# A change to a kernel

A Trainium2 kernel in raw Bass. Each change is traced through the code before it is run; then its result is given, and at the end why.

## The inputs

The reference program's inputs, by name, type and shape:

~~~text
x: float32 [8, 256, 128]
ctx_1024: float32 [8, 512, 128]
L0_attn_Wq: float32 [128, 128]
L0_attn_bq: float32 [128]
L0_attn_Wk: float32 [128, 128]
L0_attn_bk: float32 [128]
L0_attn_Wv: float32 [128, 128]
L0_attn_bv: float32 [128]
L0_attn_Wo: float32 [128, 128]
L0_attn_bo: float32 [128]
L0_xattn_Wq: float32 [128, 128]
L0_xattn_bq: float32 [128]
L0_xattn_Wk: float32 [128, 128]
L0_xattn_bk: float32 [128]
L0_xattn_Wv: float32 [128, 128]
L0_xattn_bv: float32 [128]
L0_xattn_Wo: float32 [128, 128]
L0_xattn_bo: float32 [128]
L0_ffn_router_w: float32 [8, 128]
L0_ffn_gate_w: float32 [8, 352, 128]
L0_ffn_up_w: float32 [8, 352, 128]
L0_ffn_down_w: float32 [8, 128, 352]
~~~

## The kernel

This version passes the check below. Parts that the changes do not touch are left out, as marked.

~~~python
from contextlib import ExitStack
import concourse.bass as bass
from concourse import mybir
F32 = mybir.dt.float32
F32R = mybir.dt.float32r
I32 = mybir.dt.int32
U32 = mybir.dt.uint32
ALU = mybir.AluOpType
ACT = mybir.ActivationFunctionType
AX = mybir.AxisListType
P = 128
LN_EPS = 1e-5
H, E = 16, 8
G, J = 4, 4
SCALE = 1.0 / float(E) ** 0.5
CEILING = 30.0
CH = 16
END = ("y2", "x2T", "lg")
PROJ = ("q2", "k2", "v2", "nq", "nk")
SELF = ("qk1", "v1", "s1", "p1T", "y1", "x1T")
SLOTS = {0: (("q2", "X"),), 1: (("k2", "Y"),), 2: (("qk1", "X"),), 3: (("v2", "Y"), ("worst", "Y")), 4: (("v1", "X"),),
         5: (("s1", "Y"),), 6: (("y2", "X"),), 7: (("p1T", "Y"),), 8: (("nq", "X"),), 9: (("y1", "Y"),), 10: (("nk", "X"),),
         11: (("x2T", "X"),), 12: (("lg", "X"),), 13: (("x1T", "Y"),)}
ORDER = tuple(s for n in range(CH) for s in SLOTS.get(n, ()))
BANK = dict(ORDER)
LOOP = (2, 6)
def parts(i, B):
    return ((END if 1 <= i <= B else ()) + (PROJ if 0 <= i + 1 < B else ()) + (SELF if 0 <= i + 2 < B else ())
            + (("worst",) if i == B else ()))
def fill_numbers(B):
    at, count = {}, {"X": 0, "Y": 0}
    for i in range(-2, B + 1):
        for step, bank in ORDER:
            if step in parts(i, B):
                count[bank] += 1
                at[step, i] = count[bank]
    return at
def wait_apart(eng, w, sem, count):
    if isinstance(count, int):
        eng.wait_ge(sem, count)
        return
    eng.compute_val(count)
    eng.wait_ge(w["sem"], w["n"])
    eng.wait_ge(sem, count)
def attention(nc, ctx, w, io):
    B, S, D = io["x"].shape
    SC = io["ctxT"].shape[1] // B
    QT, KT = S // P, SC // P
    x_t = io["x"].rearrange("b (t p) d -> b p t d", p=P)
    at = fill_numbers(B)
    lo, hi = LOOP
    def number(step, i, back=0):
        if isinstance(i, int):
            return at[step, i - back]
        first = at[step, lo - back]
        each = at[step, lo + 1] - at[step, lo]
        return first + each * (i - lo)
# ... lines 58 to 61 left out
    def x1T_of(b):
        return w["x1T"][:, bass.ds(b, 1)].rearrange("p b s -> p (b s)")
    def sb(name, shape, dt=F32):
        return ctx.enter_context(nc.sbuf_tensor(name, shape, dt))
    def sem(name):
        return ctx.enter_context(nc.semaphore(name))
# ... lines 68 to 70 left out
    qkT1 = sb("qkT1", [P, 2, S])
    v1 = sb("v1", [P, QT, D])
    negmax1 = sb("negmax1", [P, QT])
    shift1 = sb("shift1", [P, QT])
    p1 = sb("p1", [P, QT, S])
    sum1 = sb("sum1", [P, QT])
    rsum1 = sb("rsum1", [P, QT])
    p1T = sb("p1T", [P, QT, S])
    bv_cols = sb("bv_cols", [P, P])
    wvo = sb("wvo", [P, 2, D])
# ... lines 81 to 97 left out
    oS = sb("oS", [P, G, S])
    oT = sb("oT", [P, 2, S])
    rden = sb("rden", [P, S])
    aT = sb("aT", [P, S])
# ... lines 102 to 106 left out
    x2s = sb("x2s", [P, QT, D])
    x2T = sb("x2T", [P, S])
    half = sb("half", [P, QT])
    qd = nc.dram_tensor("q_parts", [2, P, S], F32).ap()
    kd = nc.dram_tensor("k_parts", [2, P, SC], F32).ap()
    od = nc.dram_tensor("outputs_and_sums", [2 * E, G, J, S], F32).ap()
    psS = ctx.enter_context(nc.psum_tensor("psS", [P, 2, J * S], F32))
    psO = ctx.enter_context(nc.psum_tensor("psO", [P, G, S], F32))
    psX = ctx.enter_context(nc.psum_tensor("psX", [P, 512], F32))
    psY = ctx.enter_context(nc.psum_tensor("psY", [P, 512], F32))
    ps = {"X": psX, "Y": psY}
    filled = {"X": sem("X_filled"), "Y": sem("Y_filled")}
    taken = {"X": sem("X_taken"), "Y": sem("Y_taken")}
    xT_in, xrow_in, ctx_in = sem("xT_in"), sem("xrow_in"), sem("ctx_in")
    xb_ready, rstd1_ready, x1b_ready, rstd2_ready, x2_stored = (
        sem(n) for n in ("xb_ready", "rstd1_ready", "x1b_ready", "rstd2_ready", "x2_stored"))
    negmax_ready, shift_ready, rsum_ready = sem("negmax_ready"), sem("shift_ready"), sem("rsum_ready")
    t1_ready, st1_ready, mv1_ready, ve1_ready, x1_ready = (
# ... lines 125 to 127 left out
    qhigh_ready, khigh_ready, rden_ready = sem("qhigh_ready"), sem("khigh_ready"), sem("rden_ready")
    o_out, att_in, aT_ready = sem("outputs_out"), sem("outputs_in"), sem("aT_ready")
    bv_ready, wvo_done, wvo_ready = sem("bv_cols_ready"), sem("wvo_done"), sem("wvo_ready")
    norms_ready, worst_ready, worst_all_ready = sem("norm_products_ready"), sem("worst_ready"), sem("worst_of_all_ready")
# ... lines 132 to 134 left out
    sq_ready, sk_ready = sem("sq_ready"), sem("sk_ready")
    heads_ready, vaug_cleared = sem("heads_ready"), sem("vaug_cleared")
    kd_in, qd_in, kst_in, qrep_in, qst_ready = (sem(n) for n in ("kd_in", "qd_in", "kst_in", "qrep_in", "qst_ready"))
    scores_done, probs_ready, pv_done, o_taken = (sem(n) for n in ("scores_done", "probs_ready", "pv_done", "o_taken"))
    block = ctx.enter_context(nc.Block())
    def rounds(eng, one):
        for i in range(-2, lo):
            one(i, i % 2, parts(i, B))
        with eng.Fori(0, (hi - lo) // 2) as r:
            for p in range(2):
                one(lo + p + 2 * r, p, parts(lo, B))
        for i in range(hi, B + 1):
            one(i, i % 2, parts(i, B))
    @block.sync
    def _(sp):
        for dst, src in w["first_loads"]:
            sp.dma_start(dst, src).then_inc(w["first_in"], 16)
        load_x = lambda b: sp.dma_start(xTb[:], io["xT"][:, bass.ds(b * S, S)]).then_inc(xT_in, 16)
        load_rows = lambda b: sp.dma_start(xrow[:], x_t[bass.ds(b, 1)].rearrange("b p t d -> p (b t) d")).then_inc(xrow_in, 16)
        load_ctx = lambda b: sp.dma_start(ctxb[:], io["ctxT"][:, bass.ds(b * SC, SC)]).then_inc(ctx_in, 16)
        load_x(0)
        load_rows(0)
        load_ctx(0)
        def one(i, p, steps):
            if "qk1" in steps and (not isinstance(i, int) or i > -2):
                sp.wait_ge(filled[BANK["v1"]], number("v1", i, 1))
                load_x(i + 2)
                sp.wait_ge(xb_ready, i + 2)
                load_rows(i + 2)
            if "y2" in steps:
                sp.wait_ge(o_taken, 2 * i)
                if not isinstance(i, int) or i > 1:
                    sp.wait_ge(att_in, 16 * (i - 1))
                for j in range(J):
                    sp.dma_start(od[:, :, j], oS[32 * j:32 * j + 2 * E]).then_inc(o_out, 16)
            if isinstance(i, int) and i == 0:
                sp.wait_ge(w["empty_ready"], 3)
                for dst, src in w["background"]:
                    sp.dma_start(dst, src).then_inc(w["background_in"], 16)
            if "k2" in steps:
                q = 1 - p
                for n in (number("k2", i), number("q2", i), 64 * (i + 1), 16 * (i + 2), CH * i, 64 * i, i - 1, number("v2", i)):
                    sp.compute_val(n)
                if not isinstance(i, int) or i >= 0:
                    sp.wait_ge(kst_in, 64 * (i + 1))
                    sp.wait_ge(qrep_in, 64 * (i + 1))
                sp.wait_ge(taken["X"], number("q2", i))
                sp.dma_start(qd.rearrange("c p s -> p c s"), qsplit[:].bitcast(F32)).then_inc(qd_in, 16)
                sp.wait_ge(taken["Y"], number("k2", i))
                sp.dma_start(kd.rearrange("c p s -> p c s"), ksplit[:].bitcast(F32)).then_inc(kd_in, 16)
                sp.wait_ge(qd_in, 16 * (i + 2))
                if not isinstance(i, int) or i >= 0:
                    sp.wait_ge(qst_ready, i + 1)
                for c in range(4):
                    sp.dma_start(qrep[32 * c:32 * c + 32],
                                 qd[c // 2].rearrange("(g r) s -> r g s", g=G)).then_inc(qrep_in, 16)
            if "y2" in steps:
                sp.wait_ge(o_out, 64 * i)
                if not isinstance(i, int) or i > 1:
                    sp.wait_ge(aT_ready, i - 1)
                sp.dma_start(oT[:], od.rearrange("(n e) g j s -> (e g j) n s", n=2)).then_inc(att_in, 16)
            if "k2" in steps:
                sp.wait_ge(kd_in, 16 * (i + 2))
                if not isinstance(i, int) or i >= 1:
                    sp.wait_ge(scores_done, CH * i)
                for c in range(4):
                    sp.dma_start(kst[32 * c:32 * c + 32, q].bitcast(F32),
                                 kd[c % 2].rearrange("(g r) s -> r g s", g=G)).then_inc(kst_in, 16)
                if not isinstance(i, int) or i + 2 < B:
                    sp.wait_ge(filled["Y"], number("v2", i))
                    load_ctx(i + 2)
        rounds(sp, one)
    @block.tensor
    def _(pe):
        def mm(out_, l, r, start=True, stop=True, **k):
            return nc.tensor.matmul(out_, l, r, start=start, stop=stop, **k)
        def step(name, i, p):
            bank = ps[BANK[name]]
            fill = number(name, i)
            if not isinstance(fill, int) or fill > 1:
                pe.wait_ge(taken[BANK[name]], fill - 1)
            if name == "qk1":
                pe.wait_ge(xT_in, 16 * (i + 3))
                mm(bank[:, 0:S], w["wq1"], xTb[:])
                last = mm(bank[:, S:2 * S], w["wk1"], xTb[:])
            elif name == "v1":
                if isinstance(i, int) and i == -2:
                    pe.wait_ge(w["sem"], w["n"])
                    mm(psO[:, 0, 0:D], w["wv1T"], w["wo1"])
# ... lines 224 to 226 left out
                for n in range(QT):
                    last = mm(bank[:, n * D:(n + 1) * D], xTb[:, n * P:(n + 1) * P], wvo[:, 0])
            elif name == "s1":
                pe.wait_ge(taken[BANK["qk1"]], number("qk1", i))
                for n in range(QT):
                    last = mm(bank[:, n * S:(n + 1) * S], qkT1[:, 0, n * P:(n + 1) * P], qkT1[:, 1, :])
            elif name == "p1T":
                for kt in range(QT):
                    for n in range(QT):
                        last = nc.tensor.transpose(bank[:, kt * S + n * P:kt * S + (n + 1) * P],
                                                   p1[:, n, kt * P:(kt + 1) * P], w["ident"])
            elif name == "y1":
                pe.wait_ge(taken[BANK["v1"]], number("v1", i))
                for n in range(QT):
                    for kt in range(QT):
                        last = mm(bank[:, n * D:(n + 1) * D], p1T[:, kt, n * P:(n + 1) * P], v1[:, kt, :], start=kt == 0, stop=kt == QT - 1)
            elif name == "x1T":
                pe.wait_ge(x1_ready, i + 3)
                for n in range(QT):
                    last = nc.tensor.transpose(bank[:, n * P:(n + 1) * P], x1[:, n, :], w["ident"])
            elif name == "q2":
                pe.wait_ge(taken[BANK["x1T"]], number("x1T", i, 1))
                last = mm(bank[:, 0:S], w["wq2"][:], x1T_of(i + 1))
            elif name == "k2":
                pe.wait_ge(ctx_in, 16 * (i + 2))
                last = mm(bank[:], w["wk2"][:], ctxb[:])
            elif name == "v2":
                for n in range(KT):
                    last = mm(bank[:, n * D:(n + 1) * D], ctxb[:, n * P:(n + 1) * P], w["wv2"][:])
            elif name == "nq":
                if isinstance(i, int) and i == -1:
                    pe.wait_ge(heads_ready, 1)
                pe.wait_ge(sq_ready, i + 2)
                last = mm(bank[:, 0:S], w["heads"][:], sq[:])
            elif name == "nk":
                pe.wait_ge(sk_ready, i + 2)
                last = mm(bank[:], w["heads"][:], sk[:])
            elif name == "y2":
                pe.wait_ge(aT_ready, i)
                for n in range(QT):
                    last = mm(bank[:, n * D:(n + 1) * D], aT[:, n * P:(n + 1) * P], w["wo2"][:])
            elif name == "x2T":
                pe.wait_ge(x2_ready, i)
                for n in range(QT):
# ... lines 271 to 274 left out
            else:
                pe.wait_ge(taken["X"], number("x2T", i))
                for n in range(QT):
                    last = mm(bank[:, 8 * n:8 * n + 8], x2T[:, n * P:(n + 1) * P], w["router"][:])
            last.then_inc(filled[BANK[name]], 1)
        def scores(i, p, c):
            g, kt = c // KT, c % KT
            if c == 0:
                pe.wait_ge(kst_in, 64 * (i + 1))
                pe.wait_ge(qst_ready, i + 1)
            if c >= 2 or not isinstance(i, int) or i > 0:
                pe.wait_ge(probs_ready, CH * i + c - 1)
            for jj in range(J // 2):
                last = mm(psS[:, c % 2, jj * 2 * S:(jj + 1) * 2 * S], kst[:, p, g, kt * P:(kt + 1) * P],
                          qst[:, p, g, 2 * jj:2 * jj + 2, :])
            last.then_inc(scores_done, 1)
        def times_v(i, p, c):
            g, kt = c // KT, c % KT
            if c % 8 == 0 and (not isinstance(i, int) or i > 0):
                pe.wait_ge(o_taken, 2 * i - 1 + c // 8)
            pe.wait_ge(probs_ready, CH * i + c + 1)
            for j in range(J):
                last = mm(psO[32 * j:32 * j + 32, g, :], vaug[:, p, kt, G * g + j, :], p2[:, c % NP2, j * S:(j + 1) * S],
                          start=kt == 0, stop=kt == KT - 1, tile_position=(0, 32 * j), skip_group_check=True)
            last.then_inc(pv_done, 1)
        def one(i, p, steps):
            cross = not isinstance(i, int) or 0 <= i < B
            for c in range(CH):
                if cross and c + 1 < CH:
                    scores(i, p, c + 1)
                if cross and c == CH - 1 and "k2" in steps:
                    scores(i + 1, 1 - p, 0)
                for name, _ in SLOTS.get(c, ()):
                    if name in steps:
                        step(name, i, p)
                if cross:
                    times_v(i, p, c)
            if isinstance(i, int) and i == -1:
                pe.wait_ge(vaug_cleared, 2)
                scores(0, 0, 0)
# ... lines 315 to 317 left out
    def _(act):
        def one(i, p, steps):
            cross = not isinstance(i, int) or 0 <= i < B
            for c in range(CH):
                if cross:
                    act.wait_ge(scores_done, CH * i + c + 1)
                    if c >= NP2 or not isinstance(i, int) or i > 0:
                        act.wait_ge(pv_done, CH * i + c + 1 - NP2)
                    nc.scalar.activation(p2[:, c % NP2, :], psS[:, c % 2, :], ACT.Exp, scale=SCALE,
                                         bias=-CEILING).then_inc(probs_ready, 1)
                if c == 3 and "qk1" in steps:
                    bank = ps[BANK["qk1"]]
                    act.wait_ge(filled[BANK["qk1"]], number("qk1", i))
                    nc.scalar.activation(qkT1[:, 0, :], bank[:, 0:S], ACT.Identity, bias=w["bcol"][:, 0:1])
                    nc.scalar.activation(qkT1[:, 1, :], bank[:, S:2 * S], ACT.Identity,
                                         bias=w["bcol"][:, 1:2]).then_inc(taken[BANK["qk1"]], 1)
                    if isinstance(i, int) and i == -2:
                        act.wait_ge(wvo_done, 1)
                        nc.scalar.activation(wvo[:].rearrange("p n d -> p (n d)"), psO[:, 0, 0:2 * D], ACT.Identity).then_inc(wvo_ready, 1)
                if c == 6 and "s1" in steps:
                    act.wait_ge(shift_ready, i + 3)
                    for n in range(QT):
                        last = nc.scalar.activation(p1[:, n, :], psY[:, n * S:(n + 1) * S], ACT.Exp, scale=SCALE,
                                                    bias=shift1[:, n:n + 1], accum_out=sum1[:, n:n + 1])
                    last.then_inc(taken["Y"], 1)
# ... lines 343 to 347 left out
    def _(dve):
        V = nc.vector
        def read(name, i):
            dve.wait_ge(filled[BANK[name]], number(name, i))
            return ps[BANK[name]]
        def took(name, ins):
            ins.then_inc(taken[BANK[name]], 1)
        def split(name, i, dst, n, bias, high_ready):
            bank = read(name, i)
            V.tensor_scalar(dst[:, 0, :], bank[:, 0:n], bias, None, ALU.add).then_inc(high_ready, 1)
            dve.wait_ge(high_ready, i + 2)
            took(name, V.scalar_tensor_tensor(dst[:, 1, :], bank[:, 0:n], bias, dst[:, 0, :].bitcast(F32),
                                              ALU.add, ALU.subtract))
        def statistics(src, src_ready, st, st_ready, mv, mv_ready, ve, ve_ready, count):
            dve.wait_ge(src_ready, count)
            for n in range(QT):
                last = V.bn_stats(st[:, n, :], src[:, n, :])
            last.then_inc(st_ready, 1)
            wait_apart(dve, w, st_ready, count)
            for n in range(QT):
                last = V.bn_aggr(mv[:, n, :], st[:, n, :])
            last.then_inc(mv_ready, 1)
            dve.wait_ge(mv_ready, count)
            V.tensor_scalar(ve[:], mv[:, :, 1], LN_EPS, None, ALU.add).then_inc(ve_ready, 1)
        def outputs(half, count):
            dve.wait_ge(pv_done, count)
            V.tensor_copy(oS[:, 2 * half:2 * half + 2], psO[:, 2 * half:2 * half + 2]).then_inc(o_taken, 1)
        def step(name, i, p):
# ... lines 376 to 395 left out
            elif name == "y2":
# ... lines 397 to 401 left out
                statistics(t2, t2_ready, st2, st2_ready, mv2, mv2_ready, ve2, ve2_ready, i)
            elif name == "s1":
                bank = read(name, i)
                V.tensor_reduce(negmax1[:], bank[:].rearrange("p (t k) -> p t k", t=QT), AX.X, ALU.max,
                                negate=True).then_inc(negmax_ready, 1)
                dve.wait_ge(negmax_ready, i + 3)
                V.tensor_scalar(shift1[:], negmax1[:], SCALE, None, ALU.mult).then_inc(shift_ready, 1)
            elif name == "nq":
                took(name, V.tensor_reduce(w["qnorm"][:, bass.ds(i + 1, 1)], read(name, i)[:, 0:S], AX.X, ALU.max))
            elif name == "nk":
                took(name, V.tensor_reduce(w["knorm"][:, bass.ds(i + 1, 1)], read(name, i)[:], AX.X, ALU.max))
            elif name == "p1T":
                bank = read(name, i)
                V.reciprocal(rsum1[:], sum1[:]).then_inc(rsum_ready, 1)
                took(name, V.tensor_copy(p1T[:].rearrange("p t d -> p (t d)"), bank[:]))
            elif name == "x2T":
                took(name, V.tensor_copy(x2T[:], read(name, i)[:, 0:S]))
            elif name == "y1":
                bank = read(name, i)
                dve.wait_ge(xb_ready, i + 3)
                dve.wait_ge(rsum_ready, i + 3)
                for n in range(QT):
# ... lines 424 to 426 left out
                dve.wait_ge(t1_ready, i + 3)
                dve.sem_inc(taken[BANK[name]], 1)
                statistics(t1, t1_ready, st1, st1_ready, mv1, mv1_ready, ve1, ve1_ready, i + 3)
            elif name == "worst":
                bank = read(name, i)
                V.tensor_reduce(worst_all[:], bank[0:1, 0:P], AX.X, ALU.max).then_inc(worst_all_ready, 1)
                dve.wait_ge(worst_all_ready, 1)
                dve.sem_inc(taken[BANK[name]], 1)
                V.tensor_scalar(w["unbounded"][:], worst_all[:], 0.98 * (CEILING / SCALE) ** 2, 0.0,
                                ALU.is_le, ALU.is_equal).then_inc(w["decided"], 1)
            elif name == "lg":
                took(name, V.tensor_copy(w["logits"][:, bass.ds(QT * (i - 1), QT), :],
                                         read(name, i)[:, 0:8 * QT].rearrange("p (t e) -> p t e", t=QT)))
            elif name == "x1T":
                dve.wait_ge(rstd1_ready, i + 3)
                if not isinstance(i, int) or i > -2:
                    dve.wait_ge(x1b_ready, i + 2)
                for n in range(QT):
# ... lines 445 to 447 left out
        def x1b_of(b):
            return w["x1b"][:, bass.ds(b, 1)].rearrange("p b t d -> p (b t) d")
        def one(i, p, steps):
            cross = not isinstance(i, int) or 0 <= i < B
            if not isinstance(i, int) or i >= 1:
                outputs(1, CH * i)
            if isinstance(i, int) and i == B:
                V.tensor_tensor(prod[:], w["qnorm"][:], w["knorm"][:], ALU.mult).then_inc(norms_ready, 1)
                dve.wait_ge(norms_ready, 1)
                V.tensor_reduce(worst[:], prod[:], AX.X, ALU.max).then_inc(worst_ready, 1)
            for c in range(CH):
                for name, _ in SLOTS.get(c, ()):
                    if name in steps and name != "qk1":
                        step(name, i, p)
                if c == 5 and "y2" in steps:
                    dve.wait_ge(att_in, 16 * i)
                    V.reciprocal(rden[:], oT[:, 1]).then_inc(rden_ready, 1)
                    dve.wait_ge(rden_ready, i)
                    V.tensor_tensor(aT[:], oT[:, 0], rden[:], ALU.mult).then_inc(aT_ready, 1)
                if c == 8 and "y2" in steps:
                    dve.wait_ge(rstd2_ready, i)
                    if not isinstance(i, int) or i >= 2:
                        dve.wait_ge(x2_stored, i - 1)
                    for n in range(QT):
                        last = V.tensor_scalar(x2s[:, n, :], t2[:, n, :], mv2[:, n, 0:1], rstd2[:, n:n + 1], ALU.subtract, ALU.mult)
                    last.then_inc(x2_ready, 1)
                if c == 9 and cross:
                    if not isinstance(i, int) or i >= 1:
                        dve.wait_ge(o_out, 64 * i)
                    outputs(0, CH * i + 8)
        dve.wait_ge(w["sem"], w["n"])
        dve.wait_ge(w["first_in"], 16 * len(w["first_loads"]))
        V.tensor_scalar(bv_cols[:], w["route_consts"]["ones"], w["bcol"][:, 4:5], None, ALU.mult).then_inc(bv_ready, 1)
        V.tensor_copy(w["heads"][:], w["same_head"]).then_inc(heads_ready, 1)
        rounds(dve, one)
    @block.gpsimd
    def _(pool):
        Q = nc.gpsimd
        def one(i, p, steps):
            if "qk1" in steps:
                pool.wait_ge(xrow_in, 16 * (i + 3))
                if not isinstance(i, int) or i > -2:
                    pool.wait_ge(t1_ready, i + 2)
                Q.tensor_tensor(xb[:], xrow[:], w["bo1"][:].unsqueeze(1).broadcast_to([P, QT, D]), ALU.add).then_inc(xb_ready, 1)
            if "k2" in steps:
                if not isinstance(i, int) or i >= 0:
                    pool.wait_ge(filled["X"], number("nk", i, 1))
                pool.wait_ge(khigh_ready, i + 2)
                Q.tensor_tensor(sk[:], ksplit[:, 0, :].bitcast(F32), ksplit[:, 0, :].bitcast(F32), ALU.mult).then_inc(sk_ready, 1)
                pool.wait_ge(qhigh_ready, i + 2)
                Q.tensor_tensor(sq[:], qsplit[:, 0, :].bitcast(F32), qsplit[:, 0, :].bitcast(F32), ALU.mult).then_inc(sq_ready, 1)
            if "y2" in steps:
                pool.wait_ge(ve2_ready, i)
                Q.tensor_tensor(rstd2[:], ve2[:], half[:], ALU.pow).then_inc(rstd2_ready, 1)
            if "k2" in steps:
                pool.wait_ge(qrep_in, 64 * (i + 2))
                if not isinstance(i, int) or i >= 1:
                    wait_apart(pool, w, scores_done, CH * i)
                for j in range(J):
                    last = Q.tensor_scalar(qst[:, 1 - p, :, j, :], qrep[:], w["place"][:, j:j + 1], 1.0, ALU.mult, ALU.mult)
                last.then_inc(qst_ready, 1)
            if "y2" in steps:
                pool.wait_ge(x2_ready, i)
                Q.tensor_copy(w["x2"][:, bass.ds(QT * (i - 1), QT), 0:D], x2s[:]).then_inc(x2_stored, 1)
            if "qk1" in steps:
                pool.wait_ge(ve1_ready, i + 3)
                Q.tensor_tensor(rstd1[:], ve1[:], half[:], ALU.pow).then_inc(rstd1_ready, 1)
                pool.wait_ge(x1_ready, i + 3)
                Q.tensor_tensor(x1b_of(i + 2), x1[:], w["bo2"][:].unsqueeze(1).broadcast_to([P, QT, D]), ALU.add).then_inc(x1b_ready, 1)
        def x1b_of(b):
            return w["x1b"][:, bass.ds(b, 1)].rearrange("p b t d -> p (b t) d")
# ... lines 519 to 523 left out
        Q.iota(w["x2"][:, :, D:D + 4].bitcast(I32), [[P, B * QT], [0, 4]], base=0, channel_multiplier=1).then_inc(w["empty_ready"], 1)
        pool.wait_ge(w["sem"], w["n"])
        rounds(pool, one)
        pool.wait_ge(x2_stored, B)
def exact_attention(nc, ctx, w, io):
    B, S, D = io["x"].shape
    SC = io["ctxT"].shape[1] // B
    QT, KT = S // P, SC // P
    CHUNKS, MAXIMA = G * KT, H * QT
    def sb(name, shape, dt=F32):
        return ctx.enter_context(nc.sbuf_tensor(name, shape, dt))
    def sem(name):
        return ctx.enter_context(nc.semaphore("e_" + name))
# ... lines 537 to 554 left out
    x2s = sb("e_x2s", [P, QT, D])
    x2T = sb("e_x2T", [P, S])
    half = sb("e_half", [P, QT])
    qd = nc.dram_tensor("e_q_parts", [2, P, S], F32).ap()
    kd = nc.dram_tensor("e_k_parts", [2, P, SC], F32).ap()
    md = nc.dram_tensor("e_m_parts", [H, 2, S], F32).ap()
    psS = ctx.enter_context(nc.psum_tensor("e_psS", [P, 2, J * S], F32))
    psO = ctx.enter_context(nc.psum_tensor("e_psO", [P, G, S], F32))
    psX = ctx.enter_context(nc.psum_tensor("e_psX", [P, 512], F32))
    psY = ctx.enter_context(nc.psum_tensor("e_psY", [P, 512], F32))
    cleared, vaug_cleared, start = sem("cleared"), sem("vaug_cleared"), sem("batch_may_start")
    names = ("q2", "k2", "v2", "mT", "T0", "T1", "aT", "y2", "x2T", "lg")
    done = {n: sem(n + "_done") for n in names}
    took = {n: sem(n + "_taken") for n in names}
# ... lines 569 to 574 left out
    CLEARED = 5
    def for_batches(eng, one, prepare=lambda: None):
        eng.wait_ge(w["decided"], 1)
        flag = eng.value_load(w["unbounded"][0:1, 0:1], min_val=0, max_val=1)
        with eng.If(flag > 0):
            prepare()
            with eng.Fori(0, B) as b:
                eng.wait_ge(start, b + CLEARED)
                one(b)
    block = ctx.enter_context(nc.Block())
    @block.sync
    def _(sp):
        def one(b):
            sp.dma_start(ctxb[:], io["ctxT"][:, bass.ds(b * SC, SC)]).then_inc(ctx_in, 16)
            sp.wait_ge(took["k2"], b + 1)
            sp.dma_start(kd.rearrange("c p s -> p c s"), ksplit[:].bitcast(F32)).then_inc(kd_in, 16)
            sp.wait_ge(took["q2"], b + 1)
            sp.dma_start(qd.rearrange("c p s -> p c s"), qsplit[:].bitcast(F32)).then_inc(qd_in, 16)
            sp.wait_ge(kd_in, 16 * (b + 1))
            for c, part in enumerate((0, 1, 0)):
                sp.dma_start(kst[32 * c:32 * c + 32].bitcast(F32), kd[part].rearrange("(g r) s -> r g s", g=G)).then_inc(kst_in, 16)
            sp.wait_ge(qd_in, 16 * (b + 1))
            for c, part in enumerate((0, 0, 1)):
                for j in range(J):
                    r = 32 * c + E * j
                    sp.dma_start(qst[r:r + E, :, j, :].bitcast(F32),
                                 qd[part].rearrange("(g r) s -> r g s", g=G)[E * j:E * j + E]).then_inc(qst_in, 16)
            sp.wait_ge(took["mT"], b + 1)
            sp.dma_start(md, msplit[:].bitcast(F32)).then_inc(md_in, 16)
            sp.wait_ge(md_in, 16 * (b + 1))
            for j in range(J):
                r = 96 + E * j
                sp.dma_start(qst[r:r + 2, :, j, :].bitcast(F32),
                             md[G * j:G * j + G].rearrange("g r s -> r g s")).then_inc(mst_in, 16)
        for_batches(sp, one)
    @block.tensor
    def _(pe):
        def mm(out_, l, r, start_=True, stop=True, **k):
            return nc.tensor.matmul(out_, l, r, start=start_, stop=stop, **k)
        def one(b):
            x1T_b = w["x1T"][:, bass.ds(b, 1)].rearrange("p b s -> p (b s)")
            pe.wait_ge(ctx_in, 16 * (b + 1))
            mm(psY[:], w["wk2"][:], ctxb[:]).then_inc(done["k2"], 1)
            mm(psX[:, 0:S], w["wq2"][:], x1T_b).then_inc(done["q2"], 1)
            pe.wait_ge(took["q2"], b + 1)
            for t in range(KT):
                last = mm(psX[:, t * D:(t + 1) * D], ctxb[:, t * P:(t + 1) * P], w["wv2"][:])
            last.then_inc(done["v2"], 1)
            pe.wait_ge(took["k2"], b + 1)
            pe.wait_ge(took["v2"], b + 1)
            pe.wait_ge(kst_in, 48 * (b + 1))
            pe.wait_ge(qst_in, 192 * (b + 1))
            for n in range(MAXIMA):
                g, j, t = n // (J * QT), n // QT % J, n % QT
                if n >= 2:
                    pe.wait_ge(max_taken, MAXIMA * b + n - 1)
                mm((psY, psX)[n % 2][:], qst[0:96, g, j, t * P:(t + 1) * P], kst[0:96, g, :]).then_inc(max_done, 1)
            pe.wait_ge(max_taken, MAXIMA * (b + 1))
            for t in range(QT):
                last = nc.tensor.transpose(psY[0:H, t * P:(t + 1) * P], m2[:, t].rearrange("p j g -> p (j g)"), w["ident"])
            last.then_inc(done["mT"], 1)
            pe.wait_ge(mst_in, 64 * (b + 1))
            for c in range(CHUNKS):
                g, kt = c // KT, c % KT
                if c >= 2:
                    pe.wait_ge(probs_ready, CHUNKS * b + c - 1)
                for jj in range(J // 2):
                    last = mm(psS[:, c % 2, jj * 2 * S:(jj + 1) * 2 * S], kst[:, g, kt * P:(kt + 1) * P], qst[:, g, 2 * jj:2 * jj + 2, :])
                last.then_inc(scores_done, 1)
                pe.wait_ge(probs_ready, CHUNKS * b + c + 1)
                for j in range(J):
                    last = mm(psO[32 * j:32 * j + 32, g, :], vaug[:, kt, G * g + j, :], p2[:, c % 2, j * S:(j + 1) * S],
                              start_=kt == 0, stop=kt == KT - 1, tile_position=(0, 32 * j), skip_group_check=True)
                last.then_inc(pv_done, 1)
            pe.wait_ge(o_taken, b + 1)
            for n, (name, bank) in enumerate((("T0", psX), ("T1", psY))):
                for g in range(G):
                    last = nc.tensor.transpose(bank[:, g * P:(g + 1) * P], oS[:, g, n * P:(n + 1) * P], w["ident"])
                last.then_inc(done[name], 1)
            pe.wait_ge(took["T1"], b + 1)
            for n in range(QT):
                last = nc.tensor.transpose(psX[:, n * P:(n + 1) * P], att[:, n].rearrange("p e h -> p (e h)"), w["ident"])
            last.then_inc(done["aT"], 1)
            pe.wait_ge(took["aT"], b + 1)
            for n in range(QT):
                last = mm(psY[:, n * D:(n + 1) * D], aT[:, n * P:(n + 1) * P], w["wo2"][:])
            last.then_inc(done["y2"], 1)
            pe.wait_ge(x2_ready, b + 1)
            for n in range(QT):
                last = nc.tensor.transpose(psX[:, n * P:(n + 1) * P], x2s[:, n, :], w["ident"])
            last.then_inc(done["x2T"], 1)
            pe.wait_ge(took["x2T"], b + 1)
            for n in range(QT):
                last = mm(psY[:, 8 * n:8 * n + 8], x2T[:, n * P:(n + 1) * P], w["router"][:])
            last.then_inc(done["lg"], 1)
        for_batches(pe, one)
    @block.scalar
    def _(act):
        def one(b):
            for c in range(CHUNKS):
                if c >= 2:
                    act.wait_ge(pv_done, CHUNKS * b + c - 1)
                act.wait_ge(scores_done, CHUNKS * b + c + 1)
                nc.scalar.activation(p2[:, c % 2, :], psS[:, c % 2, :], ACT.Exp, scale=SCALE).then_inc(probs_ready, 1)
        for_batches(act, one)
    @block.vector
    def _(dve):
        V = nc.vector
        def prepare():
            V.memset(kst[96:128].rearrange("p g s -> p (g s)").bitcast(F32), 1.0).then_inc(start, 1)
            V.memset(qst[:].rearrange("p g j s -> p (g j s)").bitcast(F32), 0.0).then_inc(start, 1)
        LINKS = 10
        def one(b):
            links = [0]
            def link(ins):
                links[0] += 1
                ins.then_inc(step_done, 1)
                wait_apart(dve, w, step_done, LINKS * b + links[0])
            def read(name, bank):
                dve.wait_ge(done[name], b + 1)
                return bank
            def split(name, dst, bank, n, bias):
                read(name, bank)
                link(V.tensor_scalar(dst[:, 0, :], bank[:, 0:n], bias, None, ALU.add))
                V.scalar_tensor_tensor(dst[:, 1, :], bank[:, 0:n], bias, dst[:, 0, :].bitcast(F32),
                                       ALU.add, ALU.subtract).then_inc(took[name], 1)
            split("k2", ksplit, psY, SC, w["bcol"][:, 3:4])
            split("q2", qsplit, psX, S, w["bcol"][:, 2:3])
            V.tensor_tensor(vaug[:, :, :, 0:E], read("v2", psX)[:].rearrange("p (t h e) -> p t h e", t=KT, h=H),
                            w["bv2"][:].rearrange("p (h e) -> p h e", h=H).unsqueeze(1).broadcast_to([P, KT, H, E]),
                            ALU.add).then_inc(took["v2"], 1)
            for n in range(MAXIMA):
                g, j, t = n // (J * QT), n // QT % J, n % QT
                dve.wait_ge(max_done, MAXIMA * b + n + 1)
                V.tensor_reduce(m2[:, t, j, g:g + 1], (psY, psX)[n % 2][:], AX.X, ALU.max).then_inc(max_taken, 1)
            read("mT", psY)
            link(V.tensor_scalar(msplit[:, 0, :], psY[0:H, 0:S], -1.0, None, ALU.mult))
            V.scalar_tensor_tensor(msplit[:, 1, :], psY[0:H, 0:S], -1.0, msplit[:, 0, :].bitcast(F32),
                                   ALU.mult, ALU.subtract).then_inc(took["mT"], 1)
            dve.wait_ge(pv_done, CHUNKS * (b + 1))
            V.tensor_copy(oS[:], psO[:]).then_inc(o_taken, 1)
            for n, (name, bank) in enumerate((("T0", psX), ("T1", psY))):
                T = read(name, bank)[:].rearrange("p (h c) -> p h c", c=32)
                link(V.reciprocal(rden[:, n, :], T[:, :, E]))
                V.tensor_tensor(att[:, n].rearrange("p e h -> p h e"), T[:, :, 0:E], rden[:, n, :].unsqueeze(2).broadcast_to([P, H, E]),
                                ALU.mult).then_inc(took[name], 1)
            V.tensor_copy(aT[:], read("aT", psX)[:, 0:S]).then_inc(took["aT"], 1)
            link(V.tensor_tensor(t2[:], read("y2", psY)[:, 0:QT * D].rearrange("p (t d) -> p t d", t=QT),
                                 w["x1b"][:, bass.ds(b, 1)].rearrange("p b t d -> p (b t) d"), ALU.add))
            for n in range(QT):
                last = V.bn_stats(st2[:, n, :], t2[:, n, :])
            link(last)
            for n in range(QT):
                last = V.bn_aggr(mv2[:, n, :], st2[:, n, :])
            link(last)
            V.tensor_scalar(ve2[:], mv2[:, :, 1], LN_EPS, None, ALU.add).then_inc(ve2_ready, 1)
            dve.wait_ge(rstd2_ready, b + 1)
            for n in range(QT):
                last = V.tensor_scalar(x2s[:, n, :], t2[:, n, :], mv2[:, n, 0:1], rstd2[:, n:n + 1], ALU.subtract, ALU.mult)
            last.then_inc(x2_ready, 1)
            dve.wait_ge(x2_ready, b + 1)
            link(V.tensor_copy(w["x2"][:, bass.ds(QT * b, QT), 0:D], x2s[:]))
            V.tensor_copy(x2T[:], read("x2T", psX)[:, 0:S]).then_inc(took["x2T"], 1)
            link(V.tensor_copy(w["logits"][:, bass.ds(QT * b, QT), :],
                               read("lg", psY)[:, 0:8 * QT].rearrange("p (t e) -> p t e", t=QT)))
            assert links[0] == LINKS
            dve.sem_inc(start, 1)
        for_batches(dve, one, prepare)
    @block.gpsimd
    def _(pool):
        Q = nc.gpsimd
        def prepare():
            Q.memset(vaug[:, :, :, E:32], 0.0).then_inc(vaug_cleared, 1)
            pool.wait_ge(vaug_cleared, 1)
            Q.memset(vaug[:, :, :, E:E + 1], 1.0).then_inc(start, 1)
            Q.memset(half[:], -0.5).then_inc(start, 2)
        def one(b):
            pool.wait_ge(ve2_ready, b + 1)
            Q.tensor_tensor(rstd2[:], ve2[:], half[:], ALU.pow).then_inc(rstd2_ready, 1)
        for_batches(pool, one, prepare)
def experts(nc, ctx, w, io):
    out = io["out"].rearrange("b s d -> (b s) d")
    NTOK, D = out.shape
    NT, NE, F = NTOK // P, w["logits"].shape[2], w["gu"].shape[2] // 2
    NS = w["slots"].shape[0] // P
    FC = w["down"].shape[2]
    tail = F - (FC - 1) * P
    def sb(name, shape, dt=F32):
        return ctx.enter_context(nc.sbuf_tensor(name, shape, dt))
    def sem(name):
        return ctx.enter_context(nc.semaphore(name))
# ... lines 766 to 772 left out
    before = sb("before", [P, NE, NT])
# ... lines 774 to 785 left out
    LEAD = 6
# ... lines 787 to 800 left out
    psX = ctx.enter_context(nc.psum_tensor("psXs", [P, 512], F32))
    psG = ctx.enter_context(nc.psum_tensor("psG", [P, 2, 512], F32))
    psU = ctx.enter_context(nc.psum_tensor("psU", [P, 2, 512], F32))
    psH = ctx.enter_context(nc.psum_tensor("psH", [P, 512], F32))
    psY = ctx.enter_context(nc.psum_tensor("psYs", [P, 2, 512], F32))
# ... lines 806 to 818 left out
    def pipeline(eng, one):
        loops = (NS - 1 - LEAD) // 2
        for s in range(LEAD):
            one(s, s % 2, s // 2)
        with eng.Fori(0, loops) as r:
            for p in range(2):
                one(LEAD + p + 2 * r, p, LEAD // 2 + r)
        for s in range(LEAD + 2 * loops, NS + 3):
            one(s, s % 2, s // 2)
    def inside(s, back):
        return not isinstance(s, int) or 0 <= s - back < NS
    def of(tiles, s):
        return tiles[:, bass.ds(s, 1)].rearrange("p s c -> p (s c)")
    @block.vector
    def _(dve):
        V = nc.vector
        steps = [0]
        def link(ins):
            steps[0] += 1
            ins.then_inc(routed, 1)
            dve.wait_ge(routed, steps[0])
        def by_expert(a):
            return a.unsqueeze(1).broadcast_to([P, NT, NE])
# ... lines 842 to 867 left out
        def one(s, p, h):
            if inside(s, 0):
                dve.wait_ge(silu_ready, s + 1)
                if inside(s, 2):
                    dve.wait_ge(hT_done, s - 1)
                V.tensor_tensor(hid[:, p, 0:F], silu[:, p, :], psU[:, p, 0:F], ALU.mult).then_inc(hid_ready, 1)
            if inside(s, 3):
                dve.wait_ge(rstd3_ready, s - 2)
                if inside(s, 5):
                    dve.wait_ge(stored[1 - p], 16 * (h - 2 + p))
                V.tensor_scalar(y3[:, 1 - p], t3[:, 1 - p], mv3[:, 1 - p, 0:1], rstd3[:, 1 - p:2 - p],
                                ALU.subtract, ALU.mult).then_inc(y3_ready, 1)
            if inside(s, 2):
                dve.wait_ge(y_done, s - 1)
                if isinstance(s, int) and s == 2:
                    dve.wait_ge(xs_in, 16)
                V.tensor_tensor(t3[:, p], psY[:, p, 0:D], of(xs, s - 2)[:, 0:D], ALU.add).then_inc(t3_ready, 1)
                dve.wait_ge(t3_ready, s - 1)
                V.bn_stats(st3[:, p], t3[:, p]).then_inc(st3_ready, 1)
                wait_apart(dve, w, st3_ready, s - 1)
                V.bn_aggr(mv3[:, p], st3[:, p]).then_inc(mv3_ready, 1)
                dve.wait_ge(mv3_ready, s - 1)
                V.tensor_scalar(ve3[:, p:p + 1], mv3[:, p, 1:2], LN_EPS, None, ALU.add).then_inc(ve3_ready, 1)
# ... lines 891 to 893 left out
        def mm(out_, l, r, start=True, stop=True):
            return nc.tensor.matmul(out_, l, r, start=start, stop=stop)
# ... lines 896 to 901 left out
        def turn(p, h):
            pe.wait_ge(x_turn_in[p], 16 * (h + 1))
            nc.tensor.transpose(psX[:, 0:P], x_turn[:, p, :], w["ident"]).then_inc(xT_done, 1)
        def one(s, p, h):
            if inside(s, 0):
                e = pe.value_load(expert[0:1, bass.ds(s, 1)], min_val=0, max_val=NE - 1)
                pe.wait_ge(xT_taken, s + 1)
                if inside(s, 2):
                    pe.wait_ge(hid_ready, s - 1)
                for n, bank in ((0, psG), (1, psU)):
                    last = mm(bank[:, p, 0:F], xsT[:, p, :], w["gu"][:, bass.ds(e, 1), n * F:(n + 1) * F].rearrange("k e n -> k (e n)"))
                last.then_inc(gu_done, 1)
            if inside(s, -1):
                turn(1 - p, h + p)
            if inside(s, 2):
                e = pe.value_load(expert[0:1, bass.ds(s - 2, 1)], min_val=0, max_val=NE - 1)
                pe.wait_ge(hT_taken, s - 1)
                if inside(s, 4):
                    pe.wait_ge(t3_ready, s - 3)
                for n in range(FC):
                    k = P if n < FC - 1 else tail
                    last = mm(psY[:, p, 0:D], hidT[0:k, p, n, :], w["down"][0:k, bass.ds(e, 1), n, :].rearrange("k e n -> k (e n)"),
                              start=n == 0, stop=n == FC - 1)
                last.then_inc(y_done, 1)
            if inside(s, 1):
                pe.wait_ge(hid_ready, s)
                if inside(s, 2):
                    pe.wait_ge(hT_taken, s - 1)
                for n in range(FC):
                    last = nc.tensor.transpose(psH[:, n * P:(n + 1) * P], hid[:, 1 - p, n * P:(n + 1) * P], w["ident"])
                last.then_inc(hT_done, 1)
# ... lines 933 to 937 left out
        def turned(s, p):
            act.wait_ge(xT_done, s + 1)
            if inside(s, 2):
                act.wait_ge(gu_done, s - 1)
            nc.scalar.activation(xsT[:, p, :], psX[:, 0:P], ACT.Identity).then_inc(xT_taken, 1)
        def one(s, p, h):
            if inside(s, 0):
                act.wait_ge(gu_done, s + 1)
                if inside(s, 2):
                    act.wait_ge(hid_ready, s - 1)
                nc.scalar.activation(silu[:, p, :], psG[:, p, 0:F], ACT.Silu).then_inc(silu_ready, 1)
            if inside(s, -1):
                turned(s + 1, 1 - p)
            if inside(s, 1):
                act.wait_ge(hT_done, s)
                if inside(s, 3):
                    act.wait_ge(y_done, s - 2)
                nc.scalar.activation(hidT[:, 1 - p].rearrange("p n t -> p (n t)"), psH[:, 0:FC * P], ACT.Identity).then_inc(hT_taken, 1)
# ... lines 956 to 958 left out
    def _(sp):
        sp.wait_ge(scattered, 16 * NT)
        def one(s, p, h):
            if inside(s, 0):
                if inside(s, 2):
                    sp.wait_ge(xT_done, s - 1)
                sp.dma_start(x_turn[:, p], of(tile_rows, s)[:, 0:D]).then_inc(x_turn_in[p], 16)
            if isinstance(s, int) and s == 1:
                sp.dma_start(xs[:], tile_rows).then_inc(xs_in, 16)
        pipeline(sp, one)
    @block.gpsimd
    def _(pool):
        nc.gpsimd.memset(half3[:], -0.5).then_inc(half_set, 1)
        pool.wait_ge(half_set, 1)
        pool.wait_ge(slot_ready, 1)
        pool.wait_ge(w["background_in"], 16 * len(w["background"]))
        for t in range(NT):
            nc.gpsimd.indirect_dma_start(out=w["slots"], out_offset=bass.IndirectOffsetOnAxis(ap=slot[:, t:t + 1], axis=0),
                                         in_=w["x2"][:, t, :], in_offset=None).then_inc(scattered, 16)
        def one(s, p, h):
            if inside(s, 2):
                pool.wait_ge(ve3_ready, s - 1)
                nc.gpsimd.tensor_tensor(rstd3[:, p:p + 1], ve3[:, p:p + 1], half3[:], ALU.pow).then_inc(rstd3_ready, 1)
            if inside(s, 3):
                Q = nc.gpsimd
                if inside(s, 5):
                    pool.wait_ge(stored[1 - p], 16 * (h - 2 + p))
                Q.tensor_copy(token[:, 1 - p:2 - p], of(xs, s - 3)[:, D:D + 1].bitcast(U32)).then_inc(token_ready, 1)
                wait_apart(pool, w, token_ready, s - 2)
                pool.wait_ge(y3_ready, s - 2)
                Q.indirect_dma_start(out=out, out_offset=bass.IndirectOffsetOnAxis(ap=token[:, 1 - p:2 - p], axis=0),
                                     in_=y3[:, 1 - p, :], in_offset=None, bounds_check=NTOK - 1,
                                     oob_is_err=False).then_inc(stored[1 - p], 16)
        pipeline(pool, one)
        for p in range(2):
            pool.wait_ge(stored[p], 16 * ((NS + 1 - p) // 2))
def decoder_layer(nc, x, xT, ctxT, first_weights, weights, bias_rows, gate_up, down, out):
    B, S, D = x.shape
    NT = B * S // P
    NE, F = down.shape[0], down.shape[1]
    NS = NT + NE - 1
    io = {"x": x, "xT": xT, "ctxT": ctxT, "out": out}
    with ExitStack() as whole:
        def sb(name, shape, dt=F32):
            return whole.enter_context(nc.sbuf_tensor(name, shape, dt))
        w = {"heads": sb("heads", [P, P], F32R)}
        route = {}
        def columns(tile, parts_):
            at = 0
            for into, name, n in parts_:
                into[name] = tile[:, at:at + n]
                at += n
            assert at == tile.shape[1]
# ... lines 1012 to 1022 left out
        w["x1T"] = sb("x1T", [P, B, S])
# ... lines 1024 to 1028 left out
        w["slots"] = nc.dram_tensor("slots", [NS * P, D + 4], F32).ap()
# ... lines 1030 to 1034 left out
        w["decided"] = whole.enter_context(nc.semaphore("decided"))
        w["first_in"] = whole.enter_context(nc.semaphore("first_weights_in"))
# ... lines 1037 to 1041 left out
        w["sem"] = whole.enter_context(nc.semaphore("weights_in"))
        w["background_in"] = whole.enter_context(nc.semaphore("background_in"))
        w["empty_ready"] = whole.enter_context(nc.semaphore("empty_ready"))
# ... lines 1045 to 1050 left out
def _laid_out(x, ctx_1024, **inputs):
    import numpy as np
    plain = np.ascontiguousarray
    B, S, D = x.shape
    NE, F, _ = inputs["L0_ffn_gate_w"].shape
    NT = B * S // P
    out = {"x": plain(x), "xT": plain(x.reshape(B * S, D).T), "ctxT": plain(ctx_1024.reshape(-1, D).T)}
    W = lambda layer, n: inputs[f"L0_{layer}_W{n}"]
# ... lines 1059 to 1068 left out
    out["weights"] = np.concatenate(
# ... lines 1070 to 1072 left out
        + f32(p[:, None] // E == p[None, :] // E,
# ... lines 1074 to 1076 left out
              np.tile(np.arange(NE * NT) % NT != 0, (P, 1)),
              np.tile(np.arange(NE, 0, -1), (P, 1)),
              np.ones((P, NE)),
              np.tile(np.arange(NT) * P, (P, 1)),
              np.tile(np.arange(NT + NE - 1), (P, 1))), axis=1)
    out["bias_rows"] = np.concatenate([b("attn", "o"), b("xattn", "v"), b("xattn", "o")])
    return out
def kernel(**inputs):
    import numpy as np
    import concourse.bacc as bacc
    from concourse.bass_utils import run_bass_kernel_spmd
    nc = bacc.Bacc("TRN2", target_bir_lowering=False, num_devices=1)
    arrays = _laid_out(**{k: np.asarray(v) for k, v in inputs.items()})
    args = {n: nc.dram_tensor(n, a.shape, mybir.dt.from_np(a.dtype), kind="ExternalInput").ap() for n, a in arrays.items()}
    shape = inputs["x"].shape
    out = nc.dram_tensor("out", shape, F32, kind="ExternalOutput").ap()
    decoder_layer(nc, out=out, **args)
    r = run_bass_kernel_spmd(nc, [arrays], core_ids=[0])
    return r.results[0]["out"]
~~~

## The check

Each version is built for the chip and then run in the instruction-level simulator with its race detector on. The run must end, and the outputs must be finite and agree with the reference within bounds. A version can fail by a data race, a semaphore race, a deadlock, NaN or inf, wrong values, a read of memory that it has not written, or a refusal by the build. The simulator fills memory that was never written with NaN and refuses most reads of bytes that still belong to an earlier tile.

## Change 1, to the kernel above

~~~diff
--- before.py
+++ after.py
@@ -19,8 +19,8 @@
 PROJ = ("q2", "k2", "v2", "nq", "nk")
 SELF = ("qk1", "v1", "s1", "p1T", "y1", "x1T")
 SLOTS = {0: (("q2", "X"),), 1: (("k2", "Y"),), 2: (("qk1", "X"),), 3: (("v2", "Y"), ("worst", "Y")), 4: (("v1", "X"),),
-         5: (("s1", "Y"),), 6: (("y2", "X"),), 7: (("p1T", "Y"),), 8: (("nq", "X"),), 9: (("y1", "Y"),), 10: (("nk", "X"),),
-         11: (("x2T", "X"),), 12: (("lg", "X"),), 13: (("x1T", "Y"),)}
+         5: (("s1", "Y"),), 6: (("y2", "X"),), 7: (("p1T", "Y"),), 8: (("nq", "X"),), 9: (("y1", "Y"),), 10: (("x2T", "X"),),
+         11: (("nk", "Y"),), 12: (("lg", "X"),), 13: (("x1T", "Y"),)}
 ORDER = tuple(s for n in range(CH) for s in SLOTS.get(n, ()))
 BANK = dict(ORDER)
 LOOP = (2, 6)
@@ -156,17 +156,17 @@
         load_rows(0)
         load_ctx(0)
         def one(i, p, steps):
-            if "qk1" in steps and (not isinstance(i, int) or i > -2):
-                sp.wait_ge(filled[BANK["v1"]], number("v1", i, 1))
-                load_x(i + 2)
-                sp.wait_ge(xb_ready, i + 2)
-                load_rows(i + 2)
             if "y2" in steps:
                 sp.wait_ge(o_taken, 2 * i)
                 if not isinstance(i, int) or i > 1:
                     sp.wait_ge(att_in, 16 * (i - 1))
                 for j in range(J):
                     sp.dma_start(od[:, :, j], oS[32 * j:32 * j + 2 * E]).then_inc(o_out, 16)
+            if "qk1" in steps and (not isinstance(i, int) or i > -2):
+                sp.wait_ge(filled[BANK["v1"]], number("v1", i, 1))
+                load_x(i + 2)
+                sp.wait_ge(xb_ready, i + 2)
+                load_rows(i + 2)
             if isinstance(i, int) and i == 0:
                 sp.wait_ge(w["empty_ready"], 3)
                 for dst, src in w["background"]:
@@ -182,18 +182,18 @@
                 sp.dma_start(qd.rearrange("c p s -> p c s"), qsplit[:].bitcast(F32)).then_inc(qd_in, 16)
                 sp.wait_ge(taken["Y"], number("k2", i))
                 sp.dma_start(kd.rearrange("c p s -> p c s"), ksplit[:].bitcast(F32)).then_inc(kd_in, 16)
+            if "y2" in steps:
+                sp.wait_ge(o_out, 64 * i)
+                if not isinstance(i, int) or i > 1:
+                    sp.wait_ge(aT_ready, i - 1)
+                sp.dma_start(oT[:], od.rearrange("(n e) g j s -> (e g j) n s", n=2)).then_inc(att_in, 16)
+            if "k2" in steps:
                 sp.wait_ge(qd_in, 16 * (i + 2))
                 if not isinstance(i, int) or i >= 0:
                     sp.wait_ge(qst_ready, i + 1)
                 for c in range(4):
                     sp.dma_start(qrep[32 * c:32 * c + 32],
                                  qd[c // 2].rearrange("(g r) s -> r g s", g=G)).then_inc(qrep_in, 16)
-            if "y2" in steps:
-                sp.wait_ge(o_out, 64 * i)
-                if not isinstance(i, int) or i > 1:
-                    sp.wait_ge(aT_ready, i - 1)
-                sp.dma_start(oT[:], od.rearrange("(n e) g j s -> (e g j) n s", n=2)).then_inc(att_in, 16)
-            if "k2" in steps:
                 sp.wait_ge(kd_in, 16 * (i + 2))
                 if not isinstance(i, int) or i >= 1:
                     sp.wait_ge(scores_done, CH * i)
@@ -471,7 +471,7 @@
                     for n in range(QT):
                         last = V.tensor_scalar(x2s[:, n, :], t2[:, n, :], mv2[:, n, 0:1], rstd2[:, n:n + 1], ALU.subtract, ALU.mult)
                     last.then_inc(x2_ready, 1)
-                if c == 9 and cross:
+                if c == 12 and cross:
                     if not isinstance(i, int) or i >= 1:
                         dve.wait_ge(o_out, 64 * i)
                     outputs(0, CH * i + 8)
@@ -491,7 +491,8 @@
                 Q.tensor_tensor(xb[:], xrow[:], w["bo1"][:].unsqueeze(1).broadcast_to([P, QT, D]), ALU.add).then_inc(xb_ready, 1)
             if "k2" in steps:
                 if not isinstance(i, int) or i >= 0:
-                    pool.wait_ge(filled["X"], number("nk", i, 1))
+                    for name in ("nq", "nk"):
+                        pool.wait_ge(filled[BANK[name]], number(name, i, 1))
                 pool.wait_ge(khigh_ready, i + 2)
                 Q.tensor_tensor(sk[:], ksplit[:, 0, :].bitcast(F32), ksplit[:, 0, :].bitcast(F32), ALU.mult).then_inc(sk_ready, 1)
                 pool.wait_ge(qhigh_ready, i + 2)
~~~

### Trace

1. Hunks in order.
   - SLOTS: `x2T` goes to slot 10 on X, and `nk` goes from slot 10 on X to slot 11 on Y. This touches psX, psY, filled/taken and the fill numbers from nk(-1) on.
   - sync: the oS to od stores now precede `load_x`/`load_rows`.
   - sync: the od to oT load now precedes the qrep loads.
   - vector: `outputs(0, CH * i + 8)` moves from c == 9 to c == 12 (psO g 0 and 1, oS half 0, o_taken).
   - gpsimd: one wait on X becomes two, for `nq` on X and `nk` on Y.

2. Fill numbers. In a full iteration X holds q2, qk1, v1, y2, nq, x2T, lg = 7, and Y holds k2, v2, s1, p1T, y1, nk, x1T = 7. Iterations 1 to 5 have all parts, so `first + each * (i - lo)` with each = 7 equals the table. With back=1, trip i=2 uses at[.,1] and trip 3 adds 7, giving at[.,2]. The tail from i=6 reads the table. At i=-1 (PROJ and SELF) nk follows y1 on Y, and `number("nk", 0, 1)` exists.

3. Does tensor/vector order agree on Y? Tensor runs y1 (c 9), nk (11), x1T (13). nk waits taken Y for y1, which vector raises after t1_ready. nk's reduce goes through `read` and `took` under BANK, so it reads psY and raises taken Y. x1T then waits for it. psY is 512 columns, and nk fills it as it filled psX.

4. X: x2T waits taken X for nq (vector c 8) and x2_ready i (vector c 8, after nq). Both precede vector's c 10 read. lg waits `number("x2T", i)`, exactly its fill-1. `heads_ready` is still waited for by nq at i=-1, ahead of nk in program order.

5. Is sq or sk overwritten while tensor reads it? Formerly the single X wait on nk also covered nq. Now pool waits on filled X for nq(i-1) and filled Y for nk(i-1), and both matmuls have ended. ksplit(i) is written after k2(i), behind nk(i-1) and scores(i) chunk 0. nk(i-1) waited sk_ready, so sk's read is covered; that chunk waited kst_in, so the kd store is covered.

6. Does knorm lose an ordering at the end? nk(B-2) is the last Y fill before worst, and `prod` at i=B reads knorm on vector. The Trainium skill (VectorE) warns that the drain does not make a same-engine read-after-write safe. On X, later fills used to provide the wait. Now lg(B-2), a later vector instruction in the strict FIFO, raises taken X. y2(B-1) waits for that, and vector waits filled X for y2(B-1). The kernel's `last.then_inc` loops use the same in-order completion. The reduce is therefore finished long before `prod`.

7. outputs(0) late. Trip i=2: it waits o_out 128 and pv_done 40, then o_taken becomes 5. Tensor c=8 wants o_taken 4, and the next iteration's c=0 wants 5. No tensor step from c 9 to 15 of trip 2 waits for o_taken 5 itself, and `outputs(0)` needs only tensor c 7 and the stores, so no cycle arises. Tensor meanwhile writes g 2 or 3. g 0 and 1 are rewritten only after o_taken 5, so no overwrite occurs. With QT * P = S = 256, two g values fill one bank, so the read bank is also apart.

8. oS against the stores: outputs(1) of i+1 writes half 1 after vector had waited o_out 64*i at c 12. That wait still precedes it.

9. sync, stores first. They wait o_taken 2*i, which needs tensor's iteration i-1 and vector's start of i. Could that need `load_x(i+2)`? Only qk1 of iteration i waits xT_in 16*(i+3), so it does not. `load_rows` still waits xb_ready i+2, and its reader xb(i) comes later.

10. sync, oT earlier. It waits o_out 64*i (stores already issued) and aT_ready i-1 (vector, previous c 5). Neither depends on qrep(i). The qrep loads keep qd_in and qst_ready i+1. The od overwrite keeps att_in 16*(i-1); at i=1 there is no earlier load. Issues on o_out, att_in, qrep_in and kst_in still follow a full-count wait, so increments cannot mix.

11. Pool/vector cycle: vector c 13 waits rstd1, behind qst on pool, which needs qrep. That needs the oT load, whose inputs are done by vector's c 1. Vector's c 12 wait needs only tensor c 7 and the stores. The chain runs forward.

12. Ends: worst at i=B follows nk(B-2) on Y, and its tensor wait is fill-1, met by nk's took. Part of worst, and the q2/k2/v2 vector code, are left out, but they use the same numbering helpers where visible.

13. No fault was found. The riskiest access is vector's knorm read at i=B, closed by the filled X wait of y2(B-1) behind lg(B-2). Next is pool's overwrite of sq, closed by the added nq wait. The forecast is a pass.

Verdict before the run: it passes the check (chance of passing: 86 in 100).

### Result

The version passed the check.

## Why change 1 passed

A near version deadlocked:

~~~text
DeadlockException: Deadlock detected!
simulate(): machine quiescent with 28 timeline(s) still parked — deadlock:
  Core 0: PE waits for PL, PL waits for PE.
  The program has branches, so an instruction said to be still to come may never run.
  Core 0: PE is stuck at I-506 (Matmult, kernel.py:210): sq_ready (Sem142) is 1 and must be >= 2. PL I-2740 (TensorTensor, kernel.py:498) would add 1, but comes 2 instructions after I-2737, where PL is stuck; 4 more instructions would add to it.
  Core 0: PL is stuck at I-2737 (EventSemaphore, just before kernel.py:496): X_filled (Sem105) is 9 and must b
~~~

From that version to this one:

~~~diff
--- before.py
+++ after.py
@@ -492,5 +492,6 @@
             if "k2" in steps:
                 if not isinstance(i, int) or i >= 0:
-                    pool.wait_ge(filled["X"], number("nk", i, 1))
+                    for name in ("nq", "nk"):
+                        pool.wait_ge(filled[BANK[name]], number(name, i, 1))
                 pool.wait_ge(khigh_ready, i + 2)
                 Q.tensor_tensor(sk[:], ksplit[:, 0, :].bitcast(F32), ksplit[:, 0, :].bitcast(F32), ALU.mult).then_inc(sk_ready, 1)
~~~

The change could most easily have broken where pool waits before overwriting `sk` and `sq`. `nk` moved from bank X to bank Y, so its fill number now counts on Y.

Recount for i = -2 and -1:
- X gets qk1 1, v1 2, q2 3, qk1 4, v1 5, nq 6.
- Y gets s1, p1T, y1, x1T as 1 to 4, k2 5, v2 6, s1 7, p1T 8, y1 9, nk 10, x1T 11.

The near version kept `pool.wait_ge(filled["X"], number("nk", i, 1))`. At i = 0 that asks X for 10. X then has q2 7, qk1 8, v1 9, and fill 10 is nq(0) itself. nq(0) first needs `pe.wait_ge(sq_ready, i + 2)`, that is 2, which pool adds only after its stuck wait. The message shows this: X_filled is 9, sq_ready is 1 and must be >= 2, and PE and PL wait for each other. The printed target is cut off; 10 comes from the code.

The passing version waits for X 6 (nq) and Y 10 (nk), both filled in iteration -1. Each wait now names its own step on its own bank. The code alone does not show that both are needed: `nk` follows `nq` on the tensor engine, whose matmuls complete in program order by the Trainium skill (TensorE), and no run shown here drops the `nq` wait. The rule comes from the code: a fill number is valid only on the semaphore of its own bank.

On a chip. No chip run of this version is shown, and a pass in the simulator leaves that open.

The trace in hindsight. Step 5 decided it: "pool waits on filled X for nq(i-1) and filled Y for nk(i-1)". It treated the pair as protection for `sq` and `sk`. It did not work out that Y's number 10 put on X names nq(0), which is the near version's deadlock.

The counts hold on recount: 7 fills per bank in a full iteration, `pv_done` 40, `o_taken` 5 after trip 2's late `outputs(0)`, and tensor thresholds 4 and then 5.

Step 12 rested partly on left-out lines and said so. The pass settles, for the simulator, the doubts about the moved sync blocks and the later `outputs(0)`.

To carry over. When a step moves to another PSUM bank with its own fill counter, check that every wait using its number names the new bank's semaphore. Check also whether an earlier step on the old bank had been covered only by that wait.
